# A change to a kernel

A Trainium2 kernel in raw Bass. Each change is traced through the code before it is run; then its result is given, and at the end why.

## The kernel

This version passes the check below. Parts that the changes do not touch are left out, as marked.

~~~python
import concourse.bass as bass
from concourse import mybir
from contextlib import ExitStack
F32 = mybir.dt.float32
BF16 = mybir.dt.bfloat16
FR = mybir.dt.float32r
I32 = mybir.dt.int32
U32 = mybir.dt.uint32
U16 = mybir.dt.uint16
ALU = mybir.AluOpType
ACT = mybir.ActivationFunctionType
AX = mybir.AxisListType
P = 128
QUAD = 32
EPS = 1e-5
NEWTON_STEPS = 3
RSQRT_MAGIC = float(0x5F3759DF)
D, F, E = 256, 512, 16
class Tally:
    def __init__(self, sem, base=0):
        self.sem, self.base, self.n = sem, base, 0
    def inc(self, instruction):
        instruction.then_inc(self.sem, 1)
        self.n += 1
    def wait(self, engine):
        engine.wait_ge(self.sem, self.base + self.n)
# ... lines 27 to 39 left out
RSQRT_STEPS = 3 + 3 * NEWTON_STEPS
def three(nc, out, hi, lo, stationary, moving, first, last):
    a_hi, a_lo = hi[0][stationary], lo[0][stationary]
    b_hi, b_lo = hi[1][moving], lo[1][moving]
    nc.tensor.matmul(out, a_hi, b_hi, start=first, stop=False)
    nc.tensor.matmul(out, a_hi, b_lo, start=False, stop=False)
    return nc.tensor.matmul(out, a_lo, b_hi, start=False, stop=last)
def attention(nc, d, ident, SC, B):
    H, NH, HD = 256, 16, 16
    T = 1024
    TT = T // P
    G = NH // 4
    KH = H // P
    STEPS = G * 2 * TT
    UNITS = 2 * G
    LEAD, LAG = 12, 2
    ROPE_TILES = 2
    ROT = 4
    RING = 3
    P_STEPS = 3
    LAST = B * STEPS
    CHECKS = 32 * UNITS * B
    TILES = (6, 7, 0, 1, 2, 3, 4, 5)
    BESIDE = {0: (-1, "aot", 0, 0), 1: (-1, "aot", 1, 0), 3: (0, "v", 7),
# ... lines 64 to 74 left out
    FIRST = {61: (1, "v", 0), 52: (1, "v", 1), 53: (1, "v", 2), 55: (1, "v", 3),
             58: (1, "v", 4), 59: (1, "v", 5), 60: (1, "v", 6), }
    EARLY = (0, 1, 2, 3, 6, 7, 8, 9)
    MIDDLE = (22, 23, 25, 26, 29, 30, 32, 33)
    LATE = (51, 53, 54, 55, 57, 58, 59, 62)
    def beside(V):
        b, S = V // STEPS, V % STEPS
        out = []
        if V >= 11 and S % 8 == 3:
            unit = (V - 11) // 8
            out.append(("ot", unit // UNITS, unit % UNITS))
        table = BESIDE if V >= 0 else FIRST
        if S in table:
            more, kind, *rest = table[S]
            if 0 <= b + more < B:
                out.append((kind, b + more, *rest))
        return out
    HEAD = ([("xt", 0, h, half) for half in range(2) for h in range(KH)]
            + [(n, 0, i) for i in TILES for n in ("q", "k")]
            + [("bo",)])
    TAIL = ([("ot", B - 1, UNITS - 1)] + [("aot", B - 1, h, half) for half in range(2) for h in range(KH)]
            + [("proj", B - 1, i) for i in range(TT)] + [("x2t", B - 1, h, half) for half in range(2) for h in range(KH)]
            + [("lg", B - 1, n) for n in range(4)])
    ORDER = HEAD + [item for V in range(-LEAD, LAST)
                    for item in ([("ex", V, j) for j in range(4)] if V >= 0 else []) + beside(V)] + TAIL
    PLACE = {item: n for n, item in enumerate(ORDER)}
    assert len(PLACE) == len(ORDER)
    def done(item):
        return PLACE[item] + 1
    def check(m):
        unit, n = m // 32, m % 32
        return unit, (2, 3, 0, 1)[n % 4], n // 4 % 2, 4 * (unit % 2) + n // 8
    ctx = ExitStack()
    with ctx:
        def sb(name, shape, dt):
            return ctx.enter_context(nc.sbuf_tensor("sb_" + name, shape, dt))
        def sem(name):
            return ctx.enter_context(nc.semaphore(name))
        WH = sb("WH", [P, KH, 4 * H], FR)
        WL = sb("WL", [P, KH, 4 * H], FR)
# ... lines 115 to 119 left out
        QS = [sb(f"QS{n}", [P, H], F32) for n in range(2)]
        cosb = sb("cosb", [P, ROPE_TILES, HD], BF16)
        sinb = sb("sinb", [P, ROPE_TILES, HD], BF16)
        XA = sb("XA", [P, TT, H], F32)
        XR = sb("XR", [P, TT, H], F32)
        XN2 = sb("XN2", [P, TT, H], F32)
        XH = sb("XH", [P, KH, T], FR)
        XL = sb("XL", [P, KH, T], FR)
        XT = sb("XT", [P, KH, T], F32)
        AH = sb("AH", [P, KH, T], FR)
        AL = sb("AL", [P, KH, T], FR)
        QP = [sb(f"QP{n}", [P, G, TT, 4, QUAD], BF16) for n in range(2)]
        KP = sb("KP", [P, G, TT, 4, QUAD], BF16)
        QT = [sb(f"QT{g}", [P, T], BF16) for g in range(G)]
        KT = [sb(f"KT{g}", [P, T], BF16) for g in range(G)]
        VA = [sb(f"VA{n}", [P, TT, NH, QUAD], F32) for n in range(2)]
        PR = [sb(f"PR{n}", [P, 4, 512], F32) for n in range(P_STEPS)]
        OT = sb("OT", [P, 512], F32)
        AR = sb("AR", [P, 16, HD + 1], F32)
        AO = sb("AO", [P, TT, H], F32)
        W_raw = AO[:].rearrange("p a c -> p (a c)").rearrange("p (k n) -> p k n", k=KH)
        PJ = [sb(f"PJ{n}", [P, H], F32) for n in range(4)]
        LG = sb("LG", [P, TT, E], F32)
        MX = sb("MX", [P, 2, 2, 4, 4], F32)
        rest = sb("rest", [P, 4, 4], F32)
        RD = sb("RD", [P, 16], F32)
# ... lines 146 to 165 left out
        ring = [ctx.enter_context(nc.psum_tensor(f"ring{i}", [P, 512], F32)) for i in range(RING)]
        rot = [ctx.enter_context(nc.psum_tensor(f"rot{i}", [P, 512], F32)) for i in range(ROT)]
        pv_bank = ctx.enter_context(nc.psum_tensor("pv", [P, 512], F32))
# ... lines 169 to 212 left out
        N_CONST = 7
# ... lines 214 to 216 left out
            def rows(name, b):
                return d[name][bass.ds(b * T, T), :].rearrange("(i p) h -> p i h", p=P)
# ... lines 219 to 229 left out
            def load_next(b):
                sp.wait_ge(rot_done, done(("xt", b - 1, 1, 1)))
                sp.dma_start(XA[:], rows("x", b)).then_inc(xa_in, 16)
            def store_x1(b):
                sp.wait_ge(x1_ready, TT * (b + 1))
                sp.dma_start(rows("out", b), XR[:]).then_inc(x1_out, 16)
            def store_xn2(b):
                for h in range(2):
                    sp.wait_ge(xn2_ready[h], 2 * (b + 1))
                sp.dma_start(rows("xn2", b), XN2[:]).then_inc(xn2_out, 16)
            def store_turned(b):
                sp.wait_ge(rot_done, done(("x2t", b, KH - 1, 1)))
                sp.dma_start(d["xn2T"][bass.ds(b * H, H), :].rearrange("(k p) t -> p k t", p=P), XT[:]).then_inc(xt2_out, 16)
            def turn_heads(b, g):
                sp.wait_ge(rope_done, ROPE_TILES * (2 * b + 1))
                if b == 0:
                    sp.wait_ge(k_turned, ROPE_TILES)
                sp.wait_ge(q_biased, TT * (b + 1))
                sp.wait_ge(rot_done, done(("k", b, 5)))
                if b:
                    sp.wait_ge(rot_full, done(("ex", STEPS * (b - 1) + 16 * g + 15, 3)))
                for A, out in ((QP[b % 2], QT[g]), (KP, KT[g])):
                    sp.dma_start_transpose(out[:].rearrange("p (m t) -> p m t", t=P),
                                           A[:, g].rearrange("p t j c -> p (t j c)")).then_inc(qk_turned[g], 16)
            def turn_maxima(unit):
                b, g, qh = unit // UNITS, unit % UNITS // 2, unit % 2
                sp.wait_ge(parts_ready, unit + 1)
                sp.dma_start_transpose(QT[g][:, 512 * qh:512 * qh + 512].rearrange("p (m t) -> p m t", t=P),
                                       QP[b % 2][:, g, 4 * qh:4 * qh + 4].rearrange("p t j c -> p (t j c)")
                                       ).then_inc(q2_turned[unit % 2], 16)
# ... lines 260 to 298 left out
        def _(pool):
# ... lines 300 to 305 left out
            def rope(b):
# ... lines 307 to 310 left out
                for n, A in enumerate((QP[b % 2], KP) if b else (QP[0],)):
# ... lines 312 to 314 left out
                    def over(c, t, lo, hi):
                        return c[:, t, lo:hi].unsqueeze(1).unsqueeze(1).to_broadcast([P, G, 4, hi - lo])
# ... lines 317 to 322 left out
                    for t in range(ROPE_TILES):
                        a = A[:, :, TT - ROPE_TILES + t, :, 0:HD]
                        nc.gpsimd.tensor_tensor(a, rt1[:, t], rt2[:, t], ALU.add).then_inc(rope_done, 1)
            def clear_maxima(b):
                own.inc(nc.gpsimd.memset(QP[b % 2][:].rearrange("p g t j c -> p (g t j) c")[:, :, HD:HD + 3], 0.0))
                own.wait(pool)
# ... lines 329 to 342 left out
            def split(item, hi, lo, ready):
                _, b, h, half = item
                c = slice(512 * half, 512 * half + 512)
                pool.wait_ge(rot_done, done(item))
                own.inc(nc.gpsimd.tensor_copy(hi[:, h, c], XT[:, h, c]))
                own.wait(pool)
                nc.gpsimd.tensor_tensor(lo[:, h, c], XT[:, h, c], hi[:, h, c].bitcast(F32), ALU.subtract).then_inc(ready, 1)
            def bias_q(b, i):
                pool.wait_ge(rot_done, done(("q", b, i)))
                n = TILES.index(i)
                out = QP[b % 2][:, :, i, :, 0:HD]
                nc.gpsimd.tensor_tensor(out, QS[n % 2][:].rearrange("p (g j c) -> p g j c", j=4, c=HD),
                                        b_q[:].rearrange("p (g j c) -> p g j c", j=4, c=HD), ALU.add).then_inc(q_biased, 1)
            def add_projection(b, i):
                pool.wait_ge(rot_done, done(("proj", b, i)))
                pool.wait_ge(bias_ready, TT // 2 * (b + 1))
                nc.gpsimd.tensor_tensor(XR[:, i, :], XR[:, i, :], PJ[i % 4][:], ALU.add).then_inc(x1_ready, 1)
            def add_bias(b, n):
                pool.wait_ge(xr_in, 16 * (b + 1))
                x = XR[:, 2 * n:2 * n + 2, :]
                nc.gpsimd.tensor_tensor(x, x, b_o[:].unsqueeze(1).to_broadcast([P, 2, H]), ALU.add).then_inc(bias_ready, 1)
            def fold(s, width, stop, out=None):
                while width > stop:
                    width //= 2
                    own.wait(pool)
                    to = out if out is not None and width == 1 else s[:, :, 0:width]
                    own.inc(nc.gpsimd.tensor_tensor(to, s[:, :, 0:width], s[:, :, width:2 * width], ALU.add))
# ... lines 370 to 373 left out
                def centre(half):
                    for quarter in (2 * half, 2 * half + 1):
                        c = slice(2 * quarter, 2 * quarter + 2)
                        own.inc(nc.gpsimd.tensor_tensor(to[:, c, :], src[:, c, :],
                                                        average[:, c].unsqueeze(2).to_broadcast([P, 2, H]), ALU.subtract))
# ... lines 379 to 404 left out
            def inverse_root(n):
# ... lines 406 to 416 left out
                own.wait(pool)
                nc.gpsimd.tensor_tensor(y[:], y[:], refine[:], ALU.mult).then_inc(rstd_ready[n], 1)
            def normalise(n, b, out, ready, quarter):
                pool.wait_ge(rstd_ready[n], b)
                i = slice(2 * quarter, 2 * quarter + 2)
                shape = [P, 2, H]
                nc.gpsimd.tensor_tensor(out[:, i, :], out[:, i, :], rstd[n][:, i].unsqueeze(2).to_broadcast(shape),
                                        ALU.mult).then_inc(ready[quarter // 2], 1)
            def scale(unit):
                b, g, qh = unit // UNITS, unit % UNITS // 2, unit % 2
                pool.wait_ge(recip_ready, unit + 1)
                nc.gpsimd.tensor_tensor(
                    AO[:, 4 * qh:4 * qh + 4, 64 * g:64 * g + 64].rearrange("p t (j c) -> p t j c", c=HD),
                    AR[:, :, 0:HD].rearrange("p (t j) c -> p t j c", j=4),
                    RD[:].rearrange("p (t j) -> p t j", j=4).unsqueeze(3).to_broadcast([P, 4, 4, HD]),
                    ALU.mult).then_inc(ao_ready, 1)
            def shift_logits(b):
                pool.wait_ge(top_ready, b + 1)
                if b:
                    pool.wait_ge(scored, b)
                nc.gpsimd.tensor_tensor(shifted[:], LG[:], top[:].unsqueeze(2).to_broadcast([P, TT, E]),
                                        ALU.subtract).then_inc(shifted_ready, 1)
            def scores(b):
                pool.wait_ge(total_ready, b + 1)
                nc.gpsimd.tensor_tensor(SC[:, :, b * E:b * E + E], powers[:],
                                        total[:].unsqueeze(2).to_broadcast([P, TT, E]), ALU.mult).then_inc(scored, 1)
            pool.wait_ge(ident_in, 16)
            pool.wait_ge(const_in, 16 * N_CONST)
            pool.wait_ge(const_ready, 1)
            rope(0)
            pool.wait_ge(rot_done, done(("bo",)))
            nc.gpsimd.tensor_tensor(b_o[:], b_o[:], PJ[0][:], ALU.add).then_inc(bo_ready, 1)
            pool.wait_ge(bo_ready, 1)
            for n in range(TT // 2):
# ... lines 451 to 498 left out
        def _(dve):
# ... lines 500 to 504 left out
            def gather_stats(n, src, pair):
                nc.vector.bn_stats(stats[n][:, pair, :], src[:, 2 * pair:2 * pair + 2, :].rearrange("p a c -> p c a")
                                   ).then_inc(stats_ready[n], 1)
            def newton(n, k):
                own.wait(dve)
                step = rsqrt_step(nc, k, rstd[n][:], nt1[:], nt2[:], squares[n])
                if k == RSQRT_STEPS - 1:
                    step.then_inc(rstd_ready[n], 1)
                else:
                    own.inc(step)
            def normalise(n, b, out, src, ready):
                dve.wait_ge(rstd_ready[n], b)
                for i in range(TT):
                    step = nc.vector.tensor_scalar(out[:, i, :], src[:, i, :], mean[n][:, i], rstd[n][:, i:i + 1],
                                                   ALU.subtract, ALU.mult)
                    if i % 2:
                        step.then_inc(ready[i // (TT // 2)], 1)
            def split(item, hi, lo, ready):
                _, b, h, half = item
                c = slice(512 * half, 512 * half + 512)
                dve.wait_ge(rot_done, done(item))
                own.inc(nc.vector.tensor_copy(hi[:, h, c], XT[:, h, c]))
                own.wait(dve)
                nc.vector.tensor_tensor(lo[:, h, c], XT[:, h, c], hi[:, h, c].bitcast(F32), ALU.subtract).then_inc(ready, 1)
            def maximum(m):
                unit, j, half, qt = check(m)
                dve.wait_ge(ring_full, m + 1)
                nc.vector.reduce_max(MX[:, unit % 2, half, j, qt % 4:qt % 4 + 1], ring[m % RING][:], AX.X
                                     ).then_inc(ring_done, 1)
            def join_halves(unit):
                dve.wait_ge(ring_done, 32 * (unit + 1))
                nc.vector.tensor_tensor(MX[:, unit % 2, 0], MX[:, unit % 2, 0], MX[:, unit % 2, 1],
                                        ALU.max).then_inc(maxima_ready, 1)
            def weighted(unit):
                dve.wait_ge(rot_done, done(("ot", unit // UNITS, unit % UNITS)))
                nc.vector.reciprocal(RD[:], AR[:, :, HD]).then_inc(recip_ready, 1)
            def top_logits(b):
                dve.wait_ge(rot_done, done(("lg", b, 3)))
                if b:
                    dve.wait_ge(shifted_ready, b)
                nc.vector.reduce_max(top[:], LG[:], AX.X).then_inc(top_ready, 1)
            def total_powers(b):
                dve.wait_ge(powers_ready, b + 1)
                if b:
                    dve.wait_ge(scored, b)
                own.inc(nc.vector.reduce_sum(total[:], powers[:], AX.X))
                own.wait(dve)
                nc.vector.reciprocal(total[:], total[:]).then_inc(total_ready, 1)
# ... lines 553 to 565 left out
            nc.vector.tensor_scalar(sinb[:, :, 0:HD // 2], sinb[:, :, 0:HD // 2], -1.0, None,
                                    ALU.mult).then_inc(const_ready, 1)
            dve.wait_ge(wh_ready, 1)
            nc.vector.tensor_tensor(WL[:], W_raw[:], WH[:].bitcast(F32), ALU.subtract).then_inc(wl_ready, 1)
            for n, (_, _, h, half) in enumerate(HEAD[:4]):
                c = slice(512 * half, 512 * half + 512)
# ... lines 572 to 575 left out
            def first_bias(i):
                dve.wait_ge(rot_done, done(("q", 0, i)))
                nc.vector.tensor_tensor(QP[0][:, :, i, :, 0:HD], QS[TILES.index(i) % 2][:].rearrange("p (g j c) -> p g j c", j=4, c=HD),
                                        b_q[:].rearrange("p (g j c) -> p g j c", j=4, c=HD), ALU.add).then_inc(q_biased, 1)
            def first_rope_k():
                dve.wait_ge(rot_done, done(("k", 0, 7)))
# ... lines 582 to 586 left out
                    def over(c, lo, hi):
                        return c[:, t, lo:hi].unsqueeze(1).unsqueeze(1).to_broadcast([P, G, 4, hi - lo])
# ... lines 589 to 592 left out
                for t in range(ROPE_TILES):
                    a = KP[:, :, TT - ROPE_TILES + t, :, 0:HD]
                    nc.vector.tensor_tensor(a, k1[:, t], k2[:, t], ALU.add).then_inc(k_turned, 1)
            for i in TILES:
                first_bias(i)
# ... lines 598 to 621 left out
            for i in range(TT):
                dve.wait_ge(bias_ready, TT // 2 * B)
                dve.wait_ge(rot_done, done(("proj", B - 1, i)))
                nc.vector.tensor_tensor(XR[:, i, :], XR[:, i, :], PJ[i % 4][:], ALU.add).then_inc(x1_ready, 1)
            for h in range(2):
                dve.wait_ge(xn2_ready[h], 2 * (B - 1))
# ... lines 628 to 638 left out
        def _(act):
            act.wait_ge(w_in, 64)
            nc.scalar.copy(WH[:], W_raw[:]).then_inc(wh_ready, 1)
            def empty(item):
                n = PLACE[item]
                R = rot[n % ROT]
# ... lines 645 to 700 left out
            def evacuate(unit):
                act.wait_ge(pv_done, 8 * (unit + 1))
                nc.scalar.copy(OT[:], pv_bank[:]).then_inc(ot_ready, 1)
            def gate_powers(b):
                act.wait_ge(shifted_ready, b + 1)
                nc.scalar.activation(powers[:], shifted[:], ACT.Exp).then_inc(powers_ready, 1)
# ... lines 707 to 725 left out
        def _(pe):
            pe.wait_ge(ident_in, 16)
            def bank(item):
                n = PLACE[item]
                if n >= ROT:
                    pe.wait_ge(rot_done, n - ROT + 1)
                return rot[n % ROT]
            def turned(R, src, h, half):
                for m in range(4):
                    out = nc.tensor.transpose(R[:, P * m:P * m + P], src[:, 4 * half + m, P * h:P * h + P], ident[:])
                return out
            def fill(item):
                R = bank(item)
                kind = item[0]
                if kind == "xt":
                    _, b, h, half = item
                    pe.wait_ge(xn_ready[half], 2 * (b + 1))
                    out = turned(R, XA, h, half)
                elif kind == "aot":
                    _, b, h, half = item
                    pe.wait_ge(ao_ready, UNITS * b + UNITS - 1 + half)
                    out = turned(R, AO, h, half)
                elif kind == "x2t":
                    _, b, h, half = item
                    pe.wait_ge(xn2_ready[half], 2 * (b + 1))
                    out = turned(R, XN2, h, half)
                elif kind in ("q", "k", "v"):
                    _, b, i = item
                    n = ("q", "k", "v").index(kind)
                    if b == 0:
                        pe.wait_ge(wl_ready, 1)
                    pe.wait_ge(xs_ready, 4 * b + (4 if i >= 4 else 2))
                    for h in range(KH):
                        out = three(nc, R[:, 0:H], (XH, WH), (XL, WL), (slice(None), h, slice(P * i, P * i + P)),
# ... lines 760 to 764 left out
                elif kind == "ot":
                    pe.wait_ge(ot_ready, UNITS * item[1] + item[2] + 1)
                    for m in range(4):
                        out = nc.tensor.transpose(R[:, P * m:P * m + P], OT[:, P * m:P * m + P], ident[:])
                elif kind == "proj":
                    _, b, i = item
                    pe.wait_ge(as_ready, 4 * b + (4 if i >= 4 else 2))
                    for h in range(KH):
                        out = three(nc, R[:, 0:H], (AH, WH), (AL, WL), (slice(None), h, slice(P * i, P * i + P)),
                                    (slice(None), h, slice(3 * H, 4 * H)), h == 0, h == KH - 1)
                elif kind == "lg":
                    _, b, n = item
                    pe.wait_ge(rot_done, done(("x2t", b, 1, n // 2)))
                    for m in range(2):
                        i = 2 * n + m
# ... lines 780 to 783 left out
            def head(j):
                return slice(QUAD * j, QUAD * j + QUAD)
            def score_rows(m):
                unit, j, half, qt = check(m)
                b, g = unit // UNITS, unit % UNITS // 2
                if m % 64 == 0:
                    pe.wait_ge(qk_turned[g], 32 * (b + 1))
                if m >= RING:
                    pe.wait_ge(ring_done, m - RING + 1)
                r = head(j)
                nc.tensor.matmul(ring[m % RING][:], QT[g][r, P * qt:P * qt + P], KT[g][r, 512 * half:512 * half + 512],
                                 start=True, stop=True, tile_position=(r.start, 0)).then_inc(ring_full, 1)
            def score_turned(V, j):
                unit = V // 8
                b, g, qh, kt = unit // UNITS, unit % UNITS // 2, unit % 2, V % 8
                if kt == 0 and j == 0:
                    pe.wait_ge(q2_turned[unit % 2], 16 * (unit // 2 + 1))
                R = bank(("ex", V, j))
                r = head(j)
                nc.tensor.matmul(R[:], KT[g][r, P * kt:P * kt + P], QT[g][r, 512 * qh:512 * qh + 512], start=True, stop=True,
                                 tile_position=(r.start, 0)).then_inc(rot_full, 1)
            def weigh_values(V):
                unit, kt = V // 8, V % 8
                b, g = unit // UNITS, unit % UNITS // 2
                if kt == 0 and unit:
                    pe.wait_ge(ot_ready, unit)
                pe.wait_ge(rot_done, done(("ex", V, 3)))
                for j in range(4):
                    out = nc.tensor.matmul(pv_bank[head(j), :], VA[b % 2][:, kt, 4 * g + j, :], PR[V % P_STEPS][:, j, :],
                                           start=(kt == 0), stop=(kt == TT - 1))
                out.then_inc(pv_done, 1)
# ... lines 815 to 838 left out
KD, KF = D // P, F // P
CAP = 128
def feed_forward(nc, d, ident, SC, B):
    T = 1024
    TT = T // P
    BE = B * E
    CT = 4
    N = CT * P
    RS, RE = B, E // 2
    KS, KE = 2, 4
    SHARED = RS * KS
    ROUNDS = CAP // 8
    THREES, TWOS = 4, 2
    STORED = 16 * RS
    ROWS = 16 * CT
    ctx = ExitStack()
    with ctx:
        def sb(name, shape, dt):
            return ctx.enter_context(nc.sbuf_tensor("ff_" + name, shape, dt))
        def sem(name):
            return ctx.enter_context(nc.semaphore("ff_" + name))
        shapes = [[P, KD, F], [P, KD, F], [P, KF, D]]
        W = [sb(f"W{i}", shape, F32) for i, shape in enumerate(shapes)]
        WH, WL = [[[sb(f"W{part}{q}{i}", shape, FR) for i, shape in enumerate(shapes)] for q in range(2)] for part in "HL"]
        XG = [sb(f"XG{c}", [P, CT, D], F32) for c in range(2)]
        XT = [x[:].rearrange("p t d -> p (t d)").rearrange("p (k n) -> p k n", k=KD) for x in XG]
        XH = [sb(f"XH{c}", [P, KD, N], FR) for c in range(2)]
        XL = [sb(f"XL{c}", [P, KD, N], FR) for c in range(2)]
        GL = [sb(f"GL{c}", [P, N], F32) for c in range(2)]
        HF = [sb(f"HF{c}", [P, N], F32) for c in range(2)]
        HH = [sb(f"HH{c}", [P, KF, N], FR) for c in range(2)]
        HL = [sb(f"HL{c}", [P, KF, N], FR) for c in range(2)]
        YS = [sb(f"YS{c}", [P, CT, D], F32) for c in range(2)]
# ... lines 872 to 883 left out
        taken_rows = sb("taken_rows", [P, B, E], U32)
        rows_in = sb("rows_in", [P, B], U32)
        rows_out = sb("rows_out", [P, B], U32)
        WC = [sb(f"WC{q}", [P, B], F32) for q in range(2)]
        pool_scratch = sb("pool_scratch", [P, 1], F32)
        gu = [ctx.enter_context(nc.psum_tensor(f"ff_gu{i}", [P, 2, 512], F32)) for i in range(2)]
        turned = ctx.enter_context(nc.psum_tensor("ff_turned", [P, KD, 512], F32))
        y = ctx.enter_context(nc.psum_tensor("ff_y", [P, 2, 512], F32))
        row0_in = sem("row0_in")
        w_in = [sem(f"w_in{i}") for i in range(3)]
        wh_ready = sem("wh_ready")
        wl_ready = sem("wl_ready")
        shared_in = [sem(f"shared_in{c}") for c in range(2)]
        gathered = [sem(f"gathered{c}") for c in range(2)]
        x1_in = [sem(f"x1_in{c}") for c in range(2)]
        halves_ready = sem("halves_ready")
        halves_turned = [sem(f"halves_turned{c}") for c in range(2)]
        joined = sem("joined")
        xh_ready = sem("xh_ready")
        xl_ready = sem("xl_ready")
        gu_full = sem("gu_full")
        gelu_ready = sem("gelu_ready")
        hf_ready = sem("hf_ready")
        hh_ready = sem("hh_ready")
        hl_ready = sem("hl_ready")
        y_full = sem("y_full")
        ys_ready = sem("ys_ready")
        shared_out = [sem(f"shared_out{c}") for c in range(2)]
        scattered = [sem(f"scattered{c}") for c in range(2)]
        ic_ready = sem("ic_ready")
        oc_ready = sem("oc_ready")
        wc_ready = sem("wc_ready")
# ... lines 916 to 921 left out
        own_sem = sem("own")
        block = ctx.enter_context(nc.Block())
        def groups(engine, body, R, upto=None, since=0):
            upto = R if upto is None else upto
            if since == 0:
                body(0, True, False)
                since = 1
            if min(upto, R - 1) > since:
                with engine.Fori(since, min(upto, R - 1)) as r:
                    body(r, False, False)
            if upto == R:
                body(R - 1, False, True)
        def known(n, least):
            return isinstance(n, int) and n < least
        class Chunk:
            def __init__(self, shared, r, k):
                self.shared, self.r, self.k, self.c = shared, r, k, k % 2
                self.n = KS * r + k if shared else SHARED + KE * r + k
                self.nth = r if shared else 2 * r + k // 2
                self.expert = None if shared else 2 * r + k // 2
                self.q = 1 if shared else k // 2 % 2
                self.turn = 0 if shared else self.expert + 1
                self.x_in = shared_in[self.c] if shared else gathered[self.c]
                self.x_count = (16 if shared else 16 * CT) * (self.nth + 1)
                self.ys_before = self.n if shared else SHARED + CT * (self.n - SHARED)
        def following(ch, last):
            if ch.shared:
                if ch.k < KS - 1:
                    return Chunk(True, ch.r, ch.k + 1)
                return Chunk(False, 0, 0) if last else Chunk(True, ch.r + 1, 0)
            if ch.k < KE - 1:
                return Chunk(False, ch.r, ch.k + 1)
            return None if last else Chunk(False, ch.r + 1, 0)
        def before(ch, first):
            if ch.shared:
                if ch.k:
                    return Chunk(True, ch.r, ch.k - 1)
                return None if first else Chunk(True, ch.r - 1, KS - 1)
            if ch.k:
                return Chunk(False, ch.r, ch.k - 1)
            return Chunk(True, RS - 1, KS - 1) if first else Chunk(False, ch.r - 1, KE - 1)
        def second(ch, last):
            n = ch.k + 2
            if ch.shared:
                return Chunk(False, 0, ch.k) if last else None
            if n < KE:
                return Chunk(False, ch.r, n)
            return None if last else Chunk(False, ch.r + 1, n - KE)
        def coming_expert(ch, last):
            if ch.shared:
                return (0, 0) if last else None
            if last and ch.k >= 2:
                return None
            return ch.expert + 1, 1 - ch.q
        def turn_of(e):
            return 0 if e is None else e + 1
        @block.sync
        def _(sp):
            def weights_at(e):
                if e is None:
                    return [d["SgT"], d["SuT"], d["SdT"]]
                return [d["WgT"][bass.ds(e * D, D), :], d["WuT"][bass.ds(e * D, D), :], d["WdT"][bass.ds(e * F, F), :]]
            def load_weights(e):
                for i, src in enumerate(weights_at(e)):
                    sp.dma_start(W[i][:], src.rearrange("(k p) n -> p k n", p=P)).then_inc(w_in[i], 16)
            def rows(name, n):
                return d[name][bass.ds(n * N, N), :].rearrange("(i p) h -> p i h", p=P)
            def load(r, k):
                n = r * KS + k
                if not known(n, 2):
                    sp.wait_ge(xl_ready, n - 1)
                sp.dma_start(XT[k % 2], d["xn2T"][bass.ds(r * D, D), N * k:N * k + N].rearrange("(k p) t -> p k t", p=P)
                             ).then_inc(shared_in[k % 2], 16)
            def load_x1(r, k):
                n = r * KS + k
                if not known(n, 2):
                    sp.wait_ge(ys_ready, n - 1)
                sp.dma_start(X1[k % 2][:], rows("out", n)).then_inc(x1_in[k % 2], 16)
            def store(r, k):
                n = r * KS + k
                sp.wait_ge(ys_ready, n + 1)
                sp.dma_start(rows("out", n), YS[k % 2][:]).then_inc(shared_out[k % 2], 16)
            load(0, 0)
            load_weights(None)
# ... lines 1006 to 1009 left out
            load_weights(0)
            def turn_halves(nth, c):
                sp.wait_ge(halves_ready, 2 * nth + c + 1)
                if not known(nth, 1):
                    sp.wait_ge(joined, 2 * (nth - 1) + c + 1)
                for h in range(2):
                    sp.dma_start_transpose(turned_halves[c][:, h], halves[c][:, h]
                                           ).then_inc(halves_turned[c], 16)
            def shared_group(r, first, last):
                for k in range(KS):
                    if not last:
                        load(r + 1, k)
                    if not (first and k == 0):
                        store(r if k else r - 1, (k - 1) % KS)
                    if not (last and k == KS - 1):
                        load_x1(r if k < KS - 1 else r + 1, (k + 1) % KS)
                    if last:
                        turn_halves(0, k)
            groups(sp, shared_group, RS)
            def load_next(e):
                sp.wait_ge(wl_ready, 3 * (turn_of(e) + 1))
                load_weights(e + 1)
# ... lines 1032 to 1040 left out
        def _(pool):
            def settle(own):
                if not isinstance(own.base, int) or own.base + own.n > 0:
                    own.wait(pool)
                own.inc(nc.gpsimd.tensor_tensor(pool_scratch[:], ident[:, 0:1], ident[:, 0:1], ALU.mult))
            def take_rows(to, e, own, taken):
                settle(own)
                nc.gpsimd.tensor_copy(to[:], taken_rows[:, :, bass.ds(e, 1)].rearrange("p b a -> p (b a)")
                                      ).then_inc(taken, 1)
                pool.wait_ge(taken, e + 1)
            def gather(ch, own):
                if ch.k % 2 == 0:
                    if not known(ch.expert, 1):
                        for c in range(2):
                            pool.wait_ge(gathered[c], ROWS * ch.expert)
                    take_rows(rows_in, ch.expert, own, ic_ready)
                pool.wait_ge(xl_ready, ch.n - 1)
                settle(own)
                for t in range(CT):
                    b = CT * (ch.k % 2) + t
                    nc.gpsimd.indirect_dma_start(
                        out=XG[ch.c][:, t, :], out_offset=None, in_=d["xn2"],
                        in_offset=bass.IndirectOffsetOnAxis(ap=rows_in[:, b:b + 1], axis=0)).then_inc(gathered[ch.c], 16)
            def scatter(ch, own):
                if ch.k % 2 == 0:
                    for c in range(2):
                        if known(ch.expert, 1):
                            pool.wait_ge(shared_out[c], STORED)
                        else:
                            pool.wait_ge(scattered[c], ROWS * ch.expert)
                    take_rows(rows_out, ch.expert, own, oc_ready)
                pool.wait_ge(ys_ready, ch.ys_before + CT)
                settle(own)
                for t in range(CT):
                    b = CT * (ch.k % 2) + t
                    nc.gpsimd.indirect_dma_start(
                        out=d["out"], out_offset=bass.IndirectOffsetOnAxis(ap=rows_out[:, b:b + 1], axis=0),
                        in_=YS[ch.c][:, t, :], in_offset=None, compute_op=ALU.add).then_inc(scattered[ch.c], 16)
            pool.wait_ge(lists_ready, 1)
            own = Tally(settled)
            gather(Chunk(False, 0, 0), own)
            gather(Chunk(False, 0, 1), own)
            HEAD = own.n
            PER = 2 * KE + 2 * (KE // 2)
            def group(r, first, last):
                own = Tally(settled, HEAD if first else HEAD + r * PER - 1)
                for k in range(KE):
                    if not (last and k >= KE - 2):
                        gather(Chunk(False, r if k < KE - 2 else r + 1, (k + 2) % KE), own)
                    if not (first and k == 0):
                        scatter(Chunk(False, r if k else r - 1, (k - 1) % KE), own)
            groups(pool, group, RE)
            own = Tally(settled, HEAD + RE * PER - 1 - 3)
            scatter(Chunk(False, RE - 1, KE - 1), own)
            for c in range(2):
                pool.wait_ge(scattered[c], ROWS * E)
        @block.scalar
        def _(act):
            def split_weights(e, q, i):
                act.wait_ge(w_in[i], 16 * (turn_of(e) + 1))
                nc.scalar.copy(WH[q][i][:], W[i][:]).then_inc(wh_ready, 1)
            def split_tokens(ch):
                if ch.shared:
                    act.wait_ge(ch.x_in, ch.x_count)
                else:
                    act.wait_ge(joined, ch.n - SHARED + 1)
                if not known(ch.n, 2):
                    act.wait_ge(gu_full, KF * (ch.n - 1))
                nc.scalar.copy(XH[ch.c][:], XT[ch.c]).then_inc(xh_ready, 1)
            def take_apart(ch):
                act.wait_ge(ch.x_in, ch.x_count)
                if not known(ch.nth, 1):
                    act.wait_ge(halves_turned[ch.c], 32 * ch.nth)
                words = XG[ch.c][:].rearrange("p t d -> p (t d)").bitcast(U16).rearrange("p (d h) -> p h d", h=2)
                nc.scalar.copy(halves[ch.c][:], words).then_inc(halves_ready, 1)
            def gelu(ch, f):
                act.wait_ge(gu_full, KF * ch.n + f + 1)
                nc.scalar.activation(GL[f % 2][:], gu[f % 2][:, 0, 0:N], ACT.Gelu).then_inc(gelu_ready, 1)
            def high(ch, f):
                act.wait_ge(hf_ready, KF * ch.n + f + 1)
                nc.scalar.copy(HH[ch.c][:, f, :], HF[f % 2][:]).then_inc(hh_ready, 1)
            def chunk(ch, last):
                after = following(ch, last)
                coming = coming_expert(ch, last)
                gelu(ch, 0)
                gelu(ch, 1)
                high(ch, 0)
                if after:
                    split_tokens(after)
                if second(ch, last):
                    take_apart(second(ch, last))
                gelu(ch, 2)
                high(ch, 1)
                gelu(ch, 3)
                high(ch, 2)
                if coming and ch.k % 2 == 0:
                    if not known(ch.n, 1):
                        act.wait_ge(y_full, ch.n)
                    split_weights(*coming, 0)
                elif coming:
                    split_weights(*coming, 2)
                high(ch, 3)
                if coming and ch.k % 2 == 0:
                    split_weights(*coming, 1)
            split_weights(None, 1, 0)
            split_weights(None, 1, 1)
            split_tokens(Chunk(True, 0, 0))
            split_weights(None, 1, 2)
            groups(act, lambda r, first, last: [chunk(Chunk(True, r, k), last) for k in range(KS)], RS)
            groups(act, lambda r, first, last: [chunk(Chunk(False, r, k), last) for k in range(KE)], RE)
        @block.vector
        def _(dve):
            def split_weights(e, q, i):
                dve.wait_ge(wh_ready, 3 * turn_of(e) + i + 1)
                nc.vector.tensor_tensor(WL[q][i][:], W[i][:], WH[q][i][:].bitcast(F32),
                                        ALU.subtract).then_inc(wl_ready, 1)
            def take_scores(e, q):
                if not known(e, 2):
                    dve.wait_ge(ys_ready, SHARED + CT * 2 * (e - 1))
                nc.vector.tensor_copy(WC[q][:], taken_scores[:, :, bass.ds(e, 1)].rearrange("p b a -> p (b a)")
                                      ).then_inc(wc_ready, 1)
            def split_tokens(ch):
                dve.wait_ge(xh_ready, ch.n + 1)
                nc.vector.tensor_tensor(XL[ch.c][:], XT[ch.c],
                                        XH[ch.c][:].bitcast(F32), ALU.subtract).then_inc(xl_ready, 1)
            def put_together(ch):
                dve.wait_ge(halves_turned[ch.c], 32 * (ch.nth + 1))
                words = XT[ch.c].rearrange("p k n -> p (k n)").bitcast(U16).rearrange("p (k t n h) -> p h k t n", k=KD, t=CT, h=2)
                for h in range(2):
                    out = nc.vector.tensor_copy(words[:, h], turned_halves[ch.c][:, h].rearrange("p (t k) n -> p k t n", k=KD))
                out.then_inc(joined, 1)
            def product(ch, f):
                i = KF * ch.n + f
                if not known(i, 2):
                    dve.wait_ge(hl_ready, i - 1)
                dve.wait_ge(gelu_ready, i + 1)
                nc.vector.tensor_tensor(HF[f % 2][:], GL[f % 2][:], gu[f % 2][:, 1, 0:N], ALU.mult).then_inc(hf_ready, 1)
            def low(ch, f):
                dve.wait_ge(hh_ready, KF * ch.n + f + 1)
                nc.vector.tensor_tensor(HL[ch.c][:, f, :], HF[f % 2][:], HH[ch.c][:, f, :].bitcast(F32),
                                        ALU.subtract).then_inc(hl_ready, 1)
            def result(ch):
                dve.wait_ge(y_full, ch.n + 1)
                if ch.shared and not known(ch.n, 2):
                    dve.wait_ge(shared_out[ch.c], 16 * ch.nth)
                elif not ch.shared and known(ch.n, SHARED + 2):
                    dve.wait_ge(shared_out[ch.c], STORED)
                elif not ch.shared:
                    dve.wait_ge(scattered[ch.c], ROWS * ch.nth)
                yv = y[:].rearrange("p a (c n) -> p (a c) n", n=D)
                if ch.shared:
                    dve.wait_ge(x1_in[ch.c], 16 * (ch.nth + 1))
                    nc.vector.tensor_tensor(YS[ch.c][:], yv, X1[ch.c][:], ALU.add).then_inc(ys_ready, 1)
                else:
                    dve.wait_ge(wc_ready, ch.expert + 1)
                    for t in range(CT):
                        b = CT * (ch.k % 2) + t
                        nc.vector.tensor_scalar(YS[ch.c][:, t, :], yv[:, t, :], WC[ch.q][:, b:b + 1],
                                                None, ALU.mult).then_inc(ys_ready, 1)
            def select(s, part, own):
                own.wait(dve)
                if part == 0:
                    nc.vector.memset(dve_scratch[:], 0.0)
                    own.inc(nc.vector.max(v8[:], sct[:]))
                elif part == 1:
                    nc.vector.tensor_copy(vals[:, bass.ds(8 * s, 8)], v8[:])
                    own.inc(nc.vector.max_index(i8[:], v8[:], sct[:]))
                else:
                    nc.vector.tensor_copy(inds[:, bass.ds(8 * s, 8)], i8[:])
                    own.inc(nc.vector.match_replace(sct[:], v8[:], sct[:], -1.0))
            def chunk(ch, first, last, own=None, s=0, parts=range(0)):
                def choose(n, more=False):
                    for p in parts[n:] if more else parts[n:n + 1]:
                        select(s + p // 3, p % 3, own)
                after = following(ch, last)
                past = before(ch, first)
                coming = coming_expert(ch, last)
                product(ch, 0)
                product(ch, 1)
                low(ch, 0)
                choose(0)
                choose(1)
                if after and not after.shared:
                    put_together(after)
                if after:
                    split_tokens(after)
                if past:
                    result(past)
                product(ch, 2)
                low(ch, 1)
                product(ch, 3)
                low(ch, 2)
                if coming:
                    split_weights(*coming, 0 if ch.k % 2 == 0 else 2)
                if coming and ch.k % 2 == 1:
                    take_scores(*coming)
                low(ch, 3)
                if coming and ch.k % 2 == 0:
                    split_weights(*coming, 1)
                choose(2, True)
# ... lines 1241 to 1247 left out
            def three_rounds(r, first, last):
                own = Tally(own_sem, 9 * r)
                chunk(Chunk(True, r, 0), first, last, own, 3 * r, range(0, 5))
                chunk(Chunk(True, r, 1), False, last, own, 3 * r, range(5, 9))
            def two_rounds(r, first, last):
                s = 3 * THREES + 2 * (r - THREES)
                own = Tally(own_sem, 3 * s)
                chunk(Chunk(True, r, 0), False, last, own, s, range(0, 3))
                chunk(Chunk(True, r, 1), False, last, own, s, range(3, 6))
            def shared_group(r, first, last):
                for k in range(KS):
                    chunk(Chunk(True, r, k), first and k == 0, last)
            def group(r, first, last):
                for k in range(KE):
                    chunk(Chunk(False, r, k), first and k == 0, last)
# ... lines 1263 to 1268 left out
            own.wait(dve)
            dve.wait_ge(row0_in, 16)
            nc.vector.tensor_scalar(indf[:], indf[:], row0[:], None, ALU.add).then_inc(sel_ready, 1)
            assert THREES + TWOS == RS - 2
            chunk(Chunk(True, RS - 2, 0), False, False)
            dve.wait_ge(sel_full, 1)
            own.inc(nc.vector.tensor_copy(taken_scores[:].rearrange("p b e -> p (b e)"), turned[:, 0, 0:BE]))
            nc.vector.tensor_copy(taken_rows[:].rearrange("p b e -> p (b e)"), turned[:, 1, 0:BE]).then_inc(lists_ready, 1)
            own.wait(dve)
            chunk(Chunk(True, RS - 2, 1), False, False)
            shared_group(RS - 1, False, True)
            groups(dve, group, RE)
            result(Chunk(False, RE - 1, KE - 1))
        @block.tensor
        def _(pe):
            def up(ch, f):
                i = KF * ch.n + f
                if not known(i, 2):
                    pe.wait_ge(hf_ready, i - 1)
                for m in range(2):
                    for c in range(KD):
                        out = three(nc, gu[f % 2][:, m, 0:N], (WH[ch.q][m], XH[ch.c]), (WL[ch.q][m], XL[ch.c]),
                                    (slice(None), c, slice(P * f, P * f + P)), (slice(None), c, slice(None)),
                                    c == 0, c == KD - 1)
                out.then_inc(gu_full, 1)
            def need_weights(ch, i):
                if not ch.shared or known(ch.n, 1):
                    pe.wait_ge(wl_ready, 3 * ch.turn + i)
            def down(ch):
                pe.wait_ge(hl_ready, KF * (ch.n + 1))
                need_weights(ch, 3)
                if known(ch.n, 1):
                    pe.wait_ge(sct_ready, 1)
                else:
                    pe.wait_ge(ys_ready, ch.ys_before)
                for t in range(CT):
                    for f in range(KF):
                        out = three(nc, y[:, t // 2, D * (t % 2):D * (t % 2) + D], (HH[ch.c], WH[ch.q][2]), (HL[ch.c], WL[ch.q][2]),
                                    (slice(None), f, slice(P * t, P * t + P)), (slice(None), f, slice(None)),
                                    f == 0, f == KF - 1)
                out.then_inc(y_full, 1)
            def chunk(ch, first, last):
                past = before(ch, first)
                if ch.k % 2 == 0:
                    need_weights(ch, 2)
                pe.wait_ge(xl_ready, ch.n + 1)
                up(ch, 0)
                up(ch, 1)
                if past:
                    down(past)
                up(ch, 2)
                up(ch, 3)
            for t in range(TT):
                out = nc.tensor.transpose(y[0:BE, t // 4, P * (t % 4):P * (t % 4) + P], SC[:, t, :], ident[:])
            out.then_inc(sct_full, 1)
            def shared_group(r, first, last):
                for k in range(KS):
                    chunk(Chunk(True, r, k), first and k == 0, last)
            def group(r, first, last):
                for k in range(KE):
                    chunk(Chunk(False, r, k), first and k == 0, last)
            groups(pe, shared_group, RS, RS - 2)
            chunk(Chunk(True, RS - 2, 0), False, False)
            pe.wait_ge(sel_ready, 1)
            nc.tensor.transpose(turned[:, 0, 0:BE], vals[:], ident[0:BE, 0:BE])
            nc.tensor.transpose(turned[:, 1, 0:BE], indf[:], ident[0:BE, 0:BE]).then_inc(sel_full, 1)
            chunk(Chunk(True, RS - 2, 1), False, False)
            shared_group(RS - 1, False, True)
            groups(pe, group, RE)
            down(Chunk(False, RE - 1, KE - 1))
def program(nc, d, B):
    d["xn2T"] = nc.dram_tensor("xn2T", (B * D, 1024), F32, kind="Internal").ap()
    with ExitStack() as ctx:
        SC = ctx.enter_context(nc.sbuf_tensor("gate_scores", [P, 1024 // P, B * E], F32))
        ident = ctx.enter_context(nc.sbuf_tensor("identity", [P, P], F32))
        attention(nc, d, ident, SC, B)
        feed_forward(nc, d, ident, SC, B)
def kernel(**inputs):
    import numpy as np
    import concourse.bacc as bacc
    from concourse.bass_utils import run_bass_kernel_spmd
    a = {n.split("_", 2)[2]: np.asarray(v) for n, v in inputs.items()}
    B, T, H = a["hidden_states"].shape
# ... lines 1352 to 1363 left out
    d = {n: nc.dram_tensor(n, v.shape, mybir.dt.from_np(v.dtype), kind="ExternalInput").ap() for n, v in arrays.items()}
    d["xn2"] = nc.dram_tensor("xn2", (B * T, H), F32, kind="Internal").ap()
    d["out"] = nc.dram_tensor("out", (B * T, H), F32, kind="ExternalOutput").ap()
# ... lines 1367 to 1370 left out
~~~

## The check

Each version is built for the chip and then run in the instruction-level simulator with its race detector on. The run must end, and the outputs must be finite and agree with the reference within bounds. A version can fail by a data race, a semaphore race, a deadlock, NaN or inf, wrong values, a read of memory that it has not written, or a refusal by the build. The simulator fills memory that was never written with NaN and refuses most reads of bytes that still belong to an earlier tile.

## Change 1, to the kernel above

~~~diff
--- before.py
+++ after.py
@@ -893,6 +893,7 @@
         w_in = [sem(f"w_in{i}") for i in range(3)]
         wh_ready = sem("wh_ready")
         wl_ready = sem("wl_ready")
+        tile_full = sem("tile_full")
         shared_in = [sem(f"shared_in{c}") for c in range(2)]
         gathered = [sem(f"gathered{c}") for c in range(2)]
         x1_in = [sem(f"x1_in{c}") for c in range(2)]
@@ -1061,6 +1062,14 @@
                     nc.gpsimd.indirect_dma_start(
                         out=XG[ch.c][:, t, :], out_offset=None, in_=d["xn2"],
                         in_offset=bass.IndirectOffsetOnAxis(ap=rows_in[:, b:b + 1], axis=0)).then_inc(gathered[ch.c], 16)
+            def scatter_by_tiles(ch, own):
+                settle(own)
+                for t in range(CT):
+                    b = CT * (ch.k % 2) + t
+                    pool.wait_ge(ys_ready, ch.ys_before + t + 1)
+                    nc.gpsimd.indirect_dma_start(
+                        out=d["out"], out_offset=bass.IndirectOffsetOnAxis(ap=rows_out[:, b:b + 1], axis=0),
+                        in_=YS[ch.c][:, t, :], in_offset=None, compute_op=ALU.add).then_inc(scattered[ch.c], 16)
             def scatter(ch, own):
                 if ch.k % 2 == 0:
                     for c in range(2):
@@ -1091,7 +1100,7 @@
                         scatter(Chunk(False, r if k else r - 1, (k - 1) % KE), own)
             groups(pool, group, RE)
             own = Tally(settled, HEAD + RE * PER - 1 - 3)
-            scatter(Chunk(False, RE - 1, KE - 1), own)
+            scatter_by_tiles(Chunk(False, RE - 1, KE - 1), own)
             for c in range(2):
                 pool.wait_ge(scattered[c], ROWS * E)
         @block.scalar
@@ -1197,6 +1206,14 @@
                         b = CT * (ch.k % 2) + t
                         nc.vector.tensor_scalar(YS[ch.c][:, t, :], yv[:, t, :], WC[ch.q][:, b:b + 1],
                                                 None, ALU.mult).then_inc(ys_ready, 1)
+            def result_by_tiles(ch):
+                dve.wait_ge(scattered[ch.c], ROWS * ch.nth)
+                dve.wait_ge(wc_ready, ch.expert + 1)
+                for t in range(CT):
+                    b = CT * (ch.k % 2) + t
+                    dve.wait_ge(tile_full, t + 1)
+                    nc.vector.tensor_scalar(YS[ch.c][:, t, :], y[:, t // 2, D * (t % 2):D * (t % 2) + D], WC[ch.q][:, b:b + 1],
+                                            None, ALU.mult).then_inc(ys_ready, 1)
             def select(s, part, own):
                 own.wait(dve)
                 if part == 0:
@@ -1278,7 +1295,7 @@
             chunk(Chunk(True, RS - 2, 1), False, False)
             shared_group(RS - 1, False, True)
             groups(dve, group, RE)
-            result(Chunk(False, RE - 1, KE - 1))
+            result_by_tiles(Chunk(False, RE - 1, KE - 1))
         @block.tensor
         def _(pe):
             def up(ch, f):
@@ -1307,6 +1324,17 @@
                                     (slice(None), f, slice(P * t, P * t + P)), (slice(None), f, slice(None)),
                                     f == 0, f == KF - 1)
                 out.then_inc(y_full, 1)
+            def down_by_tiles(ch):
+                need_weights(ch, 3)
+                pe.wait_ge(ys_ready, ch.ys_before)
+                for t in range(CT):
+                    for f in range(KF):
+                        if t == 0:
+                            pe.wait_ge(hl_ready, KF * ch.n + f + 1)
+                        out = three(nc, y[:, t // 2, D * (t % 2):D * (t % 2) + D], (HH[ch.c], WH[ch.q][2]), (HL[ch.c], WL[ch.q][2]),
+                                    (slice(None), f, slice(P * t, P * t + P)), (slice(None), f, slice(None)),
+                                    f == 0, f == KF - 1)
+                    out.then_inc(tile_full, 1)
             def chunk(ch, first, last):
                 past = before(ch, first)
                 if ch.k % 2 == 0:
@@ -1335,7 +1363,7 @@
             chunk(Chunk(True, RS - 2, 1), False, False)
             shared_group(RS - 1, False, True)
             groups(pe, group, RE)
-            down(Chunk(False, RE - 1, KE - 1))
+            down_by_tiles(Chunk(False, RE - 1, KE - 1))
 def program(nc, d, B):
     d["xn2T"] = nc.dram_tensor("xn2T", (B * D, 1024), F32, kind="Internal").ap()
     with ExitStack() as ctx:
~~~

### Trace

1. The diff, hunk by hunk.
- Hunk 1: a new semaphore `tile_full`.
- Hunk 2: `scatter_by_tiles` on GpSimd. It reads `YS[c][:, t, :]` and `rows_out`, accumulates into `d["out"]`, waits on `ys_ready` per tile, increments `scattered[c]` and `settled`.
- Hunk 3: the final `scatter` call becomes `scatter_by_tiles`.
- Hunk 4: `result_by_tiles` on VectorE. It reads PSUM `y` and `WC[q]`, writes `YS[c]`, waits on `scattered`, `wc_ready`, `tile_full`, increments `ys_ready`.
- Hunk 5: the final `result` call becomes `result_by_tiles`.
- Hunk 6: `down_by_tiles` on TensorE. It writes `y`, waits on `wl_ready`, `ys_ready`, `hl_ready` per `f`, increments `tile_full` per tile instead of `y_full`.
- Hunk 7: the final `down` call becomes `down_by_tiles`.

2. Numbers of the last chunk. The value of B is set in `kernel` from the shape of `hidden_states`. The printed `assert THREES + TWOS == RS - 2` gives RS = 8, so B = 8 and SHARED = 16. RE = 8, KE = 4, CT = 4, KF = 4, ROWS = 64. `Chunk(False, 7, 3)` has c = 1, n = 16 + 28 + 3 = 47, nth = 15, expert = 15, q = 1, turn = 16, `ys_before` = 16 + 4·31 = 140.

3. The layout of `y`. It is `psum_tensor("ff_y", [P, 2, 512], F32)`. One slice `y[:, a, :]` is 512 fp32 = 2 KiB per partition. The Trainium skill, under "PSUM — Partial Sum Buffer", gives a bank as 2 KiB. The tensors `gu[0]`, `gu[1]`, `turned`, `y` take 2 banks each, 8 in all, so each half of `y` is one whole bank. With D = 256 the slice `y[:, t // 2, D * (t % 2):D * (t % 2) + D]` lands as follows.
- t = 0: half 0, columns 0 to 255.
- t = 1: half 0, columns 256 to 511.
- t = 2: half 1, columns 0 to 255.
- t = 3: half 1, columns 256 to 511.
All four cover 128 partitions, so tiles 0 and 1 share a bank in every quadrant, and so do tiles 2 and 3.

4. TensorE's waits in `down_by_tiles`. `need_weights(ch, 3)` waits `wl_ready >= 51`, the same value as before: 17 weight sets times 3. `pe.wait_ge(ys_ready, ch.ys_before)` waits for 140, which VectorE reaches in `result(past)` of chunk 46, the last reader of the old `y`. Is the single `hl_ready >= KF * (ch.n + 1)` = 192 safely split? At t = 0 the waits are 189, 190, 191, 192 for f = 0 to 3. `low(ch, f)` is increment number 4·47 + f + 1 of `hl_ready`, all from VectorE, so each wait names the writer of `HL[1][:, f, :]`. `HH[1][:, f, :]` is covered because `low` first waits `hh_ready >= KF * ch.n + f + 1`. At t = 1, 2, 3 all four waits have passed. The operands are ordered. After f = 3 of t = 0 the function holds no further wait: the 12 matmuls of each of t = 1, 2, 3 follow directly.

5. Accumulation bits. Tile 1 opens with `start=True` in the bank of tile 0. That clears written-bits and not data. Tile 0 has closed its group by then, since matmuls complete in program order on TensorE. The values of tile 0 stay intact, and the same holds for tiles 2 and 3.

6. VectorE against TensorE on `y`. The old `result` waited `y_full >= ch.n + 1`, raised by the last of all 48 matmuls, so no matmul touched `y` during the reads. The new code has `dve.wait_ge(tile_full, t + 1)`. Is the read of tile t kept apart from writes into its bank?
- t = 0: `tile_full >= 1` passes when the twelfth matmul of tile 0 completes. VectorE reads half 0, columns 0 to 255. TensorE goes straight on to 12 matmuls into half 0, columns 256 to 511. No `ys_ready` wait stands before them, and the read does not wait for `tile_full >= 2`. The earlier waits `scattered[1] >= 960` and `wc_ready >= 16` do not come from TensorE's tile 1.
- t = 1: `tile_full >= 2`; TensorE writes half 1. Different banks, no conflict.
- t = 2: `tile_full >= 3`; the read is in half 1 while TensorE writes tile 3 into half 1. The same gap as at t = 0.
- t = 3: `tile_full >= 4`; TensorE is finished.
The same skill page states that two engines on one bank and quadrant collide even at disjoint columns, and that guards must go by bank and quadrant, not by address. The bytes read are ordered after their writer, but the bank is not. This is a PSUM bank conflict between the VectorE read of tile 0 and the TensorE writes of tile 1, unordered in either direction.

7. The other waits of `result_by_tiles`. For n = 47 the old code took the branch `dve.wait_ge(scattered[ch.c], ROWS * ch.nth)` = 960, kept as is. It counts 15 chunks of 4 DMAs times 16 on `scattered[1]`; the last chunk's own DMAs need `ys_ready >= 141`, which comes after this wait, so they cannot fill the count. `wc_ready >= 16` is unchanged. The operands are legal: one PSUM tensor input, an fp32 pointer scalar `WC[1][:, 4 + t]` in SBUF, an SBUF output. Neighbouring `tensor_scalar` instructions write disjoint slices of `YS[1]`.

8. `tile_full` and `y_full`. `tile_full` has one incrementer, four increments, and waits for 1 to 4; it is used outside every loop. `y_full` now ends at 47 instead of 48. Does any wait need 48? `result(past)` for chunk 46 waits 47. ScalarE's `act.wait_ge(y_full, ch.n)` runs only when `coming` exists and k is even, at most n = 44. No wait is left unmet among the printed lines.

9. `scatter_by_tiles`. The dropped block `if ch.k % 2 == 0` never ran for k = 3, so no wait is lost with it; `rows_out` was written by `take_rows` in the scatter of k = 2, which ends in `pool.wait_ge(taken, e + 1)`. The waits are `ys_ready >= 141, 142, 143, 144`, each raised by the instruction that writes `YS[1][:, t, :]`. `settle(own)` is still called once, so the count on `settled` is unchanged; it now precedes the `ys_ready` waits, and it touches only `pool_scratch` and `ident`. The four DMAs use columns b = 4 to 7 of `rows_out`, one batch each, as in the old function. Their destinations and their ordering against earlier scatters are the same as before. The final wait `scattered[c] >= 1024` is met by 16 chunks of 64. No cycle forms: TensorE needs 140 from VectorE, VectorE needs `tile_full`, GpSimd needs `ys_ready`.

10. Weighing. The counts on `hl_ready`, `ys_ready`, `scattered`, `y_full` and `tile_full` close, and no build rule is touched. One fault remains: the read of `y[:, 0, 0:256]` after `tile_full >= 1` is unordered against the matmuls into `y[:, 0, 256:512]`, and again for tiles 2 and 3 in the other bank. The missing order is a property of the code on every schedule, and the first instance comes at t = 0 of the last chunk. The forecast is a data race reported as a PSUM bank conflict. A pass would need the detector to track PSUM by bytes only.

Verdict before the run: it fails with a data race (chance of passing: 8 in 100).

### Result

The version failed with a data race.

~~~text
PsumBankConflict: PSUM bank conflict (core 0): DVE READ(ff_y) and the earlier PE WRITE(ff_y) both use PSUM bank 6, partitions 0-31, and nothing orders them: the earlier instruction is PE instruction #13044 and engine DVE is only synchronized with PE instructions through #13032.
Prior Instruction I-32586 :  PE Matmult out=[dt.float32@ff_y_set+256:[[1024, 128], [1, 256]]] in=[dt.float32r@ff_WH12_set+768:[[1024, 128], [1, 256]], dt.float32r@ff_HL1_set+1664:[[2048, 128], [1, 128]]] start_tensor_calc=False stop_tensor_calc=True tile_size=(128, 128) tile_position=(0, 0)  update:S[ff_tile_full]++1
Current Instruction I-30364 : DVE TensorScalarPtr wait:S[ff_tile_full]>=1 out=[dt.float32@ff_YS1_set:[[1024, 128], [1, 256]]] in=[dt.float32@ff_y_set:[[1024, 128], [1, 256]], dt.float32@ff_WC1_set+4:[[8, 128], [1, 1]]] op0=AluOpType.mult reverse0=False op1=AluOpType.bypass reverse1=False apply_transpose=False is_tensor_scalar_addr=False is_scalar_tensor_tensor=False is_tensor_tensor_scan=False negate_second_output=False  update:S[ff_ys_ready]++1
~~~

## Trying a fix

Step 6 found this: PE #13044 closes tile 1, VectorE has synchronized through #13032, the end of tile 0, and both use bank 6. `dve.wait_ge(tile_full, t + 1)` must count the bank's last tile instead: 2, 2, 4, 4. That covers tiles 2 and 3 too.

~~~diff
--- before.py
+++ after.py
@@ -1212,5 +1212,5 @@
                 for t in range(CT):
                     b = CT * (ch.k % 2) + t
-                    dve.wait_ge(tile_full, t + 1)
+                    dve.wait_ge(tile_full, t + 2 - t % 2)
                     nc.vector.tensor_scalar(YS[ch.c][:, t, :], y[:, t // 2, D * (t % 2):D * (t % 2) + D], WC[ch.q][:, b:b + 1],
                                             None, ALU.mult).then_inc(ys_ready, 1)
~~~

The first two reads now follow both tiles in their bank, while TensorE may write only the other half of `y`; the last two reads follow all four tiles. TensorE reaches four increments without any wait on these results, so no cycle forms, and its increments are ordered among themselves. The `ys_ready` counts stay unchanged. The remaining risk is a second fault in the per-tile scatter that the race hid, which steps 7 to 9 make unlikely. Chance of passing: 93 in 100.

The patched version passed the check.

The run confirms that ordering the reads by bank removes the reported race, and the check finds no second fault behind it; it was not run on a chip. The patch cures the fault. It gives up the overlap of tile 0's read with tile 1's matmuls, and of tile 2's with tile 3's; the overlap across banks stays. "must count the bank's last tile" is too strong: TensorE waiting on `ys_ready` before tiles 1 and 3 would also order them.

## Why change 1 failed

The rule is from the Trainium skill, "PSUM — Partial Sum Buffer": two engines on one bank and quadrant at the same time collide even at disjoint columns. In the kernel before the change, the wait on `y_full` held these reads until all 48 matmuls had completed. A chip would be harmed too where the read and the matmuls overlap in time (not run): the page gives error status 1004 and mostly wrong reads.

The trace in hindsight. Steps 3 and 6 decided it, and they hold. The result settles the doubt left in step 10: the detector tracks PSUM by bank, not by bytes alone. The second instance, tile 2 against tile 3, was not reported; the patched version orders it as well, since its last two reads wait for `tile_full >= 4`. Step 2 took B = 8 from the printed assert; the row length 8 of `WC1` in the message agrees. The offset 4 is `b = CT * (ch.k % 2) + t` at t = 0, as in step 7, and does not depend on B.

To carry over. When one wait for a whole PSUM result is split into per-tile waits, work out the bank of each tile. Check that the matmuls of later tiles do not write the bank and quadrant that VectorE or ScalarE may already be reading.
